# A change to a kernel

A Trainium2 kernel in raw Bass. Each change is traced through the code before it is run; then its result is given, and at the end why.

## The inputs

From the reference program:

~~~python
kernel_name = 'mk_prb_d1_jaxref_r8_f1d0d9'
~~~

The reference program's inputs, by name, type and shape:

~~~text
L0_attn_hidden_states: float32 [8, 256, 256]
L0_attn_w_qkvz: float32 [256, 12288]
L0_attn_w_ba: float32 [256, 64]
L0_attn_conv_w: float32 [8192, 1, 4]
L0_attn_dt_bias: float32 [32]
L0_attn_A_log: float32 [32]
L0_attn_norm_w: float32 [128]
L0_attn_w_out: float32 [4096, 256]
L0_ffn_W_up: float32 [1024, 256]
L0_ffn_b_up: float32 [1024]
L0_ffn_W_down: float32 [128, 1024]
L0_ffn_b_down: float32 [128]
L0_ffn_W_q: float32 [1024, 128]
L0_ffn_keys: float32 [8, 45, 2, 64]
L0_ffn_down_embed: float32 [2048, 128]
L0_ffn_up_embed: float32 [2048, 256]
~~~

## The kernel

This version passes the check below. Parts that the changes do not touch are left out, as marked.

~~~python
from contextlib import ExitStack
import numpy as np
import concourse.bass as bass
from concourse import mybir
F32 = mybir.dt.float32
U32 = mybir.dt.uint32
ALU = mybir.AluOpType
ACT = mybir.ActivationFunctionType
AX_X = mybir.AxisListType.X
P = 128
D = 256
KD = D // P
TILES = 16
HEADS = 16
R = 2
VH = HEADS * R
TASKS = 8
PASSES = 64
GROUPS = 4
C = 1024
EH = 8
LOADS = 16 * 10
NK = 45
K = 8
ROW = P + D
BL = 16
NB = P // BL
HB = BL // 2
LEVELS = [16, 32, 64]
C_ID, C_LE, C_GT, C_SU, C_EYE, C_MS = 0, 1, 2, 3, 4, 6
NC = C_MS + len(LEVELS)
def constants():
    i = np.arange(P)
    p, j = i[:, None], i[None, :]
    def level(n):
        off = (p // (2 * n) == j // (2 * n)) & (p // n == j // n + 1)
        return np.eye(P) - off
    eye = np.broadcast_to(np.eye(BL).reshape(1, BL * BL), (P, BL * BL))
    m = [np.eye(P), p <= j, p > j, p < j, eye[:, :P], eye[:, P:]] + [level(n) for n in LEVELS]
    m = np.stack([np.asarray(a, np.float32) for a in m], 1).reshape(P, NC * P)
    tail = np.zeros((P, 16), np.float32)
    tail[:, 0:8] = np.arange(8)
    return np.ascontiguousarray(np.concatenate([m, tail], 1))
def program(nc, x, wkq, wvz, ckq, cvv, woh, wba, dtb, alog, nw, wup, bup, wdn, bdn, wq, keys, table, consts, out):
    ctx = ExitStack()
    with ctx:
        def sb(name, shape, dt=F32):
            return ctx.enter_context(nc.sbuf_tensor(name, shape, dt))
        def sem(name):
            return ctx.enter_context(nc.semaphore(name))
        ps = ctx.enter_context(nc.psum_tensor("ps", [P, 8, 512], F32))
        cst = sb("cst", [P, NC * P + 16])
        acc = sb("acc", [P, TILES, D])
        xnT = sb("xnT", [P, KD, TILES * P])
        idx_all = sb("idx_all", [P, TILES, EH * K], U32)
        prob_all = sb("prob_all", [P, TILES, EH * K])
        h2_all = sb("h2_all", [P, TILES, P])
        gates = sb("gates", [P, 4, TILES, VH])
        ones = sb("ones", [P, 16])
        powers = sb("powers", [P, 16])
        nwc = sb("nwc", [P, 1])
        def mask(c, n=1):
            m = cst[:, c * P:(c + 1) * P]
            return m if n == 1 else m.unsqueeze(1).broadcast_to([P, n, P])
        ident = mask(C_ID)
        iota8 = cst[:, NC * P:NC * P + 8]
        loaded_x = sem("loaded_x")
        loaded_rest = sem("loaded_rest")
        loaded_kq = sem("loaded_kq")
        loaded_up = sem("loaded_up")
        loaded = sem("loaded")
        s_out = sem("s_out")
        arrived = sem("arrived")
        go = sem("go")
        passed = sem("passed")
        s_ones = sem("s_ones")
        zeroed = sem("zeroed")
        resumed = sem("resumed")
        gathered = sem("gathered")
        WT = P * P + P
        whole = nc.dram_tensor("whole", (3, TASKS * WT), F32, kind="Internal").ap()
        def matrices(s, g=None):
            w = whole[s].rearrange("(t e) -> t e", e=WT)[:, 0:P * P].rearrange("t (p c) -> p t c", p=P)
            return w if g is None else w[:, 4 * g:4 * g + 4, :]
        def diagonal(s):
            w = whole[s]
            return bass.AP(tensor=w.tensor, offset=w.offset, ap=[[BL * P + BL, TASKS * NB], [P, BL], [1, BL]])
        names = ("stat_v rstd_p xn_v xT_t xT_s ba_t ba_s up_t up_s h2_t q_t q_s sim_t sim_s "
                 "tr_t tr_s step_v sc_v exp_s "
                 "w_kq w_vz wo_in xb_in blocks_out blocks_in inv_out inv_in "
                 "diff_t exp_done kk_t ss_t v_t e_t x_t xt_t proj_t y0_t s_t o0_t ks_t y1_t o1_t "
                 "yt_t out_t silu_s sq_s rv_s x_s xt_s tap_s z_s S_s qs_s sumsq_s yT_s "
                 "km_v kq_v ssk_v s_v at_v e_v conv_v ys0_v r1_v ys1_v xg_v acc_v rms_v elim_v dot_v "
                 "gn_p gm_p cols_p pick_p norm_p mt_p rms_p y_p zero_p scal_step silu_e sim_v mix_v "
                 "h2_s gate_v gate_s").split()
        sm = {n: sem(n) for n in names}
        nums = [s.num for s in sm.values()]
        assert nums == list(range(nums[0], nums[0] + len(nums)))
        block = ctx.enter_context(nc.Block())
        class Step:
            def __init__(self, eng, s):
                self.eng, self.s, self.n = eng, s, 0
            def did(self, ins):
                ins.then_inc(self.s, 1)
                self.n += 1
                return self.n
            def wait(self, n=None):
                self.eng.wait_ge(self.s, self.n if n is None else n)
        per = dict(proj_t=6, diff_t=2, kk_t=2, ss_t=2, e_t=6, x_t=4, xt_t=6, v_t=3, y0_t=1, yt_t=2, s_t=1, o0_t=1, ks_t=2,
                   y1_t=1, o1_t=1, out_t=2, silu_e=1, exp_done=2, tap_s=8, x_s=4, xt_s=6, silu_s=4, sq_s=2, sumsq_s=8,
                   rv_s=8, S_s=1, qs_s=4, z_s=2, yT_s=2, dot_v=1, xg_v=4, e_v=6, conv_v=4, km_v=1, kq_v=1, ssk_v=2,
                   s_v=1, at_v=2, rms_v=1, mix_v=1, elim_v=1, ys0_v=2, ys1_v=2, r1_v=4, acc_v=2, cols_p=1, zero_p=1,
                   gn_p=1, gm_p=8, rms_p=1, y_p=8, pick_p=1, norm_p=1, mt_p=2, w_vz=32, xb_in=16, wo_in=16, w_kq=32,
                   blocks_out=32, blocks_in=16, inv_out=32, inv_in=64)
        place = {"u": 0}
        def at(name, n):
            return place["u"] * per[name] + n
        def last(name, n=None):
            return (place["u"] - 1) * per[name] + (per[name] if n is None else n)
        def end_pass(eng, n):
            eng.drain().then_inc(arrived, 1)
            eng.wait_ge(go, n + 1)
            eng.sem_inc(resumed)
        route = ExitStack()
        def rb(name, shape, dt=F32):
            return route.enter_context(nc.sbuf_tensor(name, shape, dt))
        N = 4 * P
        wup_sb = rb("wup_sb", [P, KD, C])
        wdn_sb = rb("wdn_sb", [P, C // P, P])
        wq_sb = rb("wq_sb", [P, 8 * P])
        bup_sb = rb("bup_sb", [P, C // P])
        bdn_sb = rb("bdn_sb", [P, 1])
        wba_sb = rb("wba_sb", [P, KD, 2 * VH])
        keys_sb = rb("keys_sb", [P, 8, 2 * NK])
        dt_sb = rb("dt_sb", [P, VH])
        alog_sb = rb("alog_sb", [P, VH])
        stat = rb("stat", [P, TILES, 6])
        mv = rb("mv", [P, TILES, 2])
        rstd = rb("rstd", [P, TILES])
        xn = rb("xn", [P, TILES, D])
        ba_all = rb("ba_all", [P, TILES, 2 * VH])
        hT = rb("hT", [P, C // P, N])
        h2T = rb("h2T", [P, N])
        qTg = rb("qTg", [P, 8, N])
        sim = rb("sim", [P, 4, 16 * NK])
        top = rb("top", [P, 16, K])
        topi = rb("topi", [P, 16 * K], U32)
        topf = rb("topf", [P, 16, K])
        grid = rb("grid", [P, EH, K * K])
        sc = rb("sc", [P, 4, EH, K])
        pk = rb("pk", [P, EH * K], U32)
        pki = rb("pki", [P, 2, EH * K], U32)
        pkf = rb("pkf", [P, 2, EH * K])
        hot = rb("hot", [P, 2, EH * K, K])
        ij = rb("ij", [P, 2, EH * K])
        ex = rb("ex", [P, 4 * EH, K])
# ... lines 157 to 164 left out
        xb = sb("xb", [P, KD, N])
        gn = sb("gn", [P, TASKS])
        gm = sb("gm", [P, TASKS, P])
        raw = sb("raw", [P, 2, N])
        sq = sb("sq", [P, 2, N])
# ... lines 170 to 173 left out
        DT = sb("DT", [P, TASKS, P])
        HALF = HB * BL + HB
        bk = sb("bk", [NB * TASKS, 2 * HALF])
        xr = sb("xr", [NB * TASKS, 2 * HALF])
        def rows_of(t):
            return t[:, 0:BL * BL].rearrange("n (j i) -> n j i", i=BL)
        def halves_of(t):
            return t[:, :].rearrange("n (h e) -> n h e", e=HALF)[:, :, 0:HB * BL].rearrange("n h (j i) -> n h j i", i=BL)
# ... lines 182 to 197 left out
        X = sb("X", [P, TASKS, P])
        XT = sb("XT", [P, TASKS, P])
        E = sb("E", [P, TASKS, P])
        Y = E
        RV = sb("RV", [P, TASKS, P])
        Kd = sb("Kd", [P, 2, R, P])
        S = sb("S", [P, 2, R * P])
        QS = sb("QS", [P, 2, R * P])
# ... lines 206 to 210 left out
        rows = sb("rows", [P, 16, ROW])
        h2c = sb("h2c", [P, P])
        dot = sb("dot", [P, 16])
        zc = sb("zc", [P, 2, 16])
        mix = sb("mix", [P, 2, D])
        KCH, QCH = 0, 1
        def task(b, c, r):
            return (2 * b + c) * R + r
        def half_tasks(buf, c):
            return buf[:, :, :].rearrange("p (b c r) d -> p b c r d", b=2, c=2)[:, :, c, :, :]
        @block.sync
        def _(sp):
# ... lines 223 to 238 left out
            def clear(n):
                sp.wait_ge(arrived, 4 * n + 4)
                sp.sem_inc(passed)
                sp.sem_clear(range(nums[0], nums[-1] + 1)).then_inc(go, 1)
            def load_kq(h, ready):
                sp.dma_start(Wkq[:, :, :], wkq[bass.ds(h, 1), :, :, :].rearrange("a p k c -> p (a k) c")).then_inc(ready, 16)
                sp.dma_start(cwkq[:, :, :], ckq[bass.ds(h, 1), :, :, :].rearrange("a p k c -> p (a k) c")).then_inc(ready, 16)
            def load_wo(h):
                sp.dma_start(wo[:, :, :], woh[bass.ds(h, 1), :, :, :].rearrange("a p k c -> p (a k) c")).then_inc(sm["wo_in"], 16)
            def one_pass(f, nx, b):
                if place["u"]:
# ... lines 250 to 252 left out
                if f is None:
                    load_wo((b + HEADS - 1) % HEADS)
                    return
                sp.dma_start(Wvz[:, :, :], wvz[bass.ds(f % HEADS, 1), :, :, :].rearrange("a p k c -> p (a k) c")).then_inc(sm["w_vz"], 16)
                sp.dma_start(cwv[:, :, :], cvv[bass.ds(f % HEADS, 1), :, :, :].rearrange("a p k c -> p (a k) c")).then_inc(sm["w_vz"], 16)
                sp.dma_start(xb[:, :, :], xnT[:, :, bass.ds((f // HEADS) * N, N)]).then_inc(sm["xb_in"], 16)
                if b is not None:
                    load_wo((b + HEADS - 1) % HEADS)
# ... lines 261 to 266 left out
                if f + 1 < PASSES:
                    load_kq((f + 1) % HEADS, sm["w_kq"])
                sp.wait_ge(sm["elim_v"], at("elim_v", 1))
                for s, src in enumerate((rows_of(xr), xrT[:, :, :])):
# ... lines 271 to 278 left out
                if f + 1 < PASSES:
                    sp.wait_ge(sm["w_kq"], at("w_kq", 32))
                sp.wait_ge(sm["w_vz"], at("w_vz", 32))
                sp.wait_ge(sm["xb_in"], at("xb_in", 16))
                if b is not None:
                    sp.wait_ge(sm["wo_in"], at("wo_in", 16))
            clear(0)
            load_kq(0, loaded_kq)
# ... lines 287 to 298 left out
            o = out.rearrange("(t p) d -> p t d", p=P)
            sp.wait_ge(sm["mix_v"], last("mix_v"))
            sp.wait_ge(sm["acc_v"], last("acc_v"))
            sp.dma_start(o[:, 0:TILES - 4, :], acc[:, 0:TILES - 4, :]).then_inc(s_out, 16)
            for b in range(2):
                t = TILES - 4 + 2 * b
                sp.wait_ge(sm["acc_v"], at("acc_v", b + 1))
                sp.dma_start(o[:, t:t + 2, :], acc[:, t:t + 2, :]).then_inc(s_out, 16)
            sp.wait_ge(sm["wo_in"], at("wo_in", 16))
            sp.wait_ge(s_out, 48)
        @block.tensor
        def _(pe):
            mm = pe.matmul
            def turn(g):
                pe.wait_ge(sm["xn_v"], 4 * g + 4)
                if g:
                    pe.wait_ge(sm["xT_s"], 2 * g)
                for k in range(KD):
                    for t in range(4):
                        done = pe.transpose(ps[:, k, t * P:(t + 1) * P], xn[:, 4 * g + t, k * P:(k + 1) * P], ident)
                    done.then_inc(sm["xT_t"], 1)
            def up(g):
                pe.wait_ge(sm["xT_s"], 2 * g + 2)
                for c in range(8):
                    if c >= 2:
                        pe.wait_ge(sm["up_s"], 8 * g + c - 1)
                    for k in range(KD):
                        done = mm(ps[:, 3 + c % 2, :], wup_sb[:, k, c * P:(c + 1) * P], xnT[:, k, N * g:N * g + N],
                                  start=k == 0, stop=k == KD - 1)
                    done.then_inc(sm["up_t"], 1)
# ... lines 329 to 344 left out
            def similarities(g):
                pe.wait_ge(sm["q_s"], 8 * g + 8)
                for t in range(4):
                    if g or t:
                        pe.wait_ge(sm["sim_s"], 8 * g + 2 * t)
                    for j in range(8):
                        done = mm(ps[:, 6 + j // 4, (j % 4) * 90:(j % 4) * 90 + 90], qTg[:, j, t * P:(t + 1) * P],
                                  keys_sb[:, j, :], start=True, stop=True)
                        if j % 4 == 3:
                            done.then_inc(sm["sim_t"], 1)
# ... lines 355 to 373 left out
            gall = gates[:, 3, :, :].rearrange("p t v -> p (t v)")
            mm(ps[:, 0, :], mask(C_LE), gall, start=True, stop=True).then_inc(sm["x_t"], 1)
            mm(ps[:, 1, :], mask(C_GT), gall, start=True, stop=True).then_inc(sm["x_t"], 1)
            for g in range(1, GROUPS):
                up(g)
# ... lines 379 to 381 left out
            def finish_transposes():
                for g in range(2):
                    pe.wait_ge(sm["y_p"], at("y_p", 4 * g + 4))
                    for a in range(4 * g, 4 * g + 4):
                        done = pe.transpose(ps[:, 2 + g, (a % 4) * P:(a % 4 + 1) * P], xg[:, a, :], ident)
                    done.then_inc(sm["yt_t"], 1)
            def finish_out(g):
                pe.wait_ge(sm["wo_in"], at("wo_in", 16))
                pe.wait_ge(sm["yT_s"], at("yT_s", g + 1))
                for c in range(2):
                    for r in range(R):
                        done = mm(ps[:, 2 + g, c * D:(c + 1) * D], yT[:, task(g, c, r), :], wo[:, r, :],
                                  start=r == 0, stop=r == R - 1)
                done.then_inc(sm["out_t"], 1)
            def one_pass(f, nx, back):
# ... lines 397 to 400 left out
                def projection(u):
                    bank = (7, 6, 7, 6, 7, 6)[u]
                    if u < 4:
                        w = Wkq[:, :, u * P:(u + 1) * P] if u < 2 else Wvz[:, :, (u - 2) * P:(u - 1) * P]
                        for k in range(KD):
                            done = mm(ps[:, bank, :], w[:, k, :], xnT[:, k, bass.ds(pn * N, N)], start=k == 0, stop=k == KD - 1)
                    else:
                        for t in range(2 * (u - 4), 2 * (u - 4) + 2):
                            for k in range(KD):
                                done = mm(ps[:, bank, (t % 2) * 256:(t % 2) * 256 + 256], xb[:, k, t * P:(t + 1) * P],
                                          Wvz[:, k, 2 * P:4 * P], start=k == 0, stop=k == KD - 1)
                    done.then_inc(sm["proj_t"], 1)
                def differences(g):
                    mm(ps[:, 7 - g, :], mask(C_GT), gm[:, 4 * g:4 * g + 4, :].rearrange("p a i -> p (a i)"),
                       start=True, stop=True).then_inc(sm["diff_t"], 1)
                def products(w, bank):
                    pe.wait_ge(sm["silu_s"], at("silu_s", w + 1))
                    for t in range(4):
                        done = mm(ps[:, bank, t * P:(t + 1) * P], qkv[:, KCH, t * P:(t + 1) * P],
                                  qkv[:, w, t * P:(t + 1) * P], start=True, stop=True)
                    done.then_inc(sm["kk_t"], 1)
                def squares(w, bank):
                    pe.wait_ge(sm["sq_s"], at("sq_s", w + 1))
                    for t in range(4):
                        done = mm(ps[:, bank, t:t + 1], sq[:, w, t * P:(t + 1) * P], ones[:, 0:1], start=True, stop=True)
                    done.then_inc(sm["ss_t"], 1)
                def level_E(lv):
                    src = X16 if lv == 0 else X
                    for g in range(2):
                        if lv:
                            pe.wait_ge(sm["x_s"], at("x_s", 2 * (lv - 1) + g + 1))
                        for a in range(4 * g, 4 * g + 4):
                            done = mm(ps[:, g, (a % 4) * P:(a % 4 + 1) * P], AT_b[:, a, :], src[:, a, :], start=True, stop=True)
                        done.then_inc(sm["e_t"], 1)
                def level_X(lv, g):
                    src = XT16 if lv == 0 else XT
                    if lv:
                        pe.wait_ge(sm["xt_s"], at("xt_s", 2 * (lv - 1) + g + 1))
                    pe.wait_ge(sm["e_v"], at("e_v", 2 * lv + g + 1))
                    if lv == 0 and place["u"]:
                        pe.wait_ge(sm["acc_v"], last("acc_v", g + 1))
                    if lv < len(LEVELS) - 1:
                        for a in range(4 * g, 4 * g + 4):
                            done = mm(ps[:, 2 + g, (a % 4) * P:(a % 4 + 1) * P], src[:, a, :], E[:, a, :], start=True, stop=True)
                        done.then_inc(sm["x_t"], 1)
                    if lv == 0 and place["u"] and g == 0:
                        pe.wait_ge(sm["qs_s"], last("qs_s"))
                    if lv == 0:
                        pe.wait_ge(sm["xg_v"], at("xg_v", 2))
                    for a in range(4 * g, 4 * g + 4):
                        done = mm(ps[:, 4 + g, (a % 4) * P:(a % 4 + 1) * P], E[:, a, :], src[:, a, :], start=True, stop=True)
                    done.then_inc(sm["xt_t"], 1)
                def four(bank, c, lhs, rhs):
                    for b in range(2):
                        for r in range(R):
                            a, o = task(b, c, r), (2 * b + r) * P
                            done = mm(ps[:, bank, o:o + P], lhs(b, r, a), rhs[:, a, :], start=True, stop=True)
                    return done
                if not back:
                    pe.wait_ge(loaded_kq, 32)
                    pe.wait_ge(sm["gm_p"], at("gm_p", 8))
                if place["u"] and front:
                    pe.wait_ge(sm["gm_p"], last("gm_p"))
                    pe.wait_ge(sm["z_s"], last("z_s", 1))
                if front:
                    differences(0)
                if place["u"] and front:
                    pe.wait_ge(sm["z_s"], last("z_s"))
                if front:
                    differences(1)
                if place["u"]:
                    pe.wait_ge(sm["inv_in"], last("inv_in"))
                    pe.wait_ge(sm["ys1_v"], last("ys1_v"))
                if back:
                    level_E(0)
                if place["u"] and front:
                    pe.wait_ge(sm["w_kq"], last("w_kq"))
                if front:
                    pe.wait_ge(sm["exp_done"], at("exp_done", 1))
                    projection(0)
                if back:
                    level_X(0, 0)
                    level_X(0, 1)
                    level_E(1)
                if front:
                    pe.wait_ge(sm["exp_done"], at("exp_done", 2))
                    products(0, 6)
                    pe.wait_ge(sm["tap_s"], at("tap_s", 2))
                    squares(0, 7)
                    pe.wait_ge(sm["km_v"], at("km_v", 1))
                    projection(1)
                if back:
                    level_X(1, 0)
                    level_X(1, 1)
                    level_E(2)
                    for t in range(4):
                        for r in range(R):
                            o = ((t % 2) * R + r) * P
                            done = pe.transpose(ps[:, 2 + t // 2, o:o + P], qkv_b[:, 2 + r, t * P:(t + 1) * P], ident)
                        if t % 2:
                            done.then_inc(sm["v_t"], 1)
                    pe.wait_ge(sm["e_v"], at("e_v", 5))
                    for b in range(2):
                        done = pe.transpose(ps[:, 0, b * P:(b + 1) * P], qkv_b[:, KCH, 2 * b * P:(2 * b + 1) * P], ident)
# ... lines 505 to 513 left out
                if front:
                    pe.wait_ge(sm["w_vz"], at("w_vz", 32))
                    pe.wait_ge(sm["kq_v"], at("kq_v", 1))
                    projection(2)
# ... lines 518 to 525 left out
                if back:
                    pe.wait_ge(sm["ys0_v"], at("ys0_v", 2))
                    four(0, 0, lambda b, r, a: Kd[:, b, r, :], Y).then_inc(sm["s_t"], 1)
                    if place["u"]:
                        pe.wait_ge(sm["mt_p"], last("mt_p"))
                    four(4, 0, lambda b, r, a: MT_b[:, a, :], Y).then_inc(sm["o0_t"], 1)
                    finish_out(0)
                if front:
                    pe.wait_ge(sm["xb_in"], at("xb_in", 16))
                    pe.wait_ge(sm["tap_s"], at("tap_s", 6))
                    projection(4)
# ... lines 537 to 565 left out
        def _(act):
            A = act.activation
            def take_turned(g):
                for k in range(KD):
                    act.wait_ge(sm["xT_t"], 2 * g + k + 1)
                    A(xnT[:, k, N * g:N * g + N], ps[:, k, :], ACT.Copy).then_inc(sm["xT_s"], 1)
            def take_up(g):
                if g:
                    act.wait_ge(sm["h2_t"], g)
                for c in range(8):
                    act.wait_ge(sm["up_t"], 8 * g + c + 1)
                    A(hT[:, c, :], ps[:, 3 + c % 2, :], ACT.Silu, bias=bup_sb[:, c:c + 1]).then_inc(sm["up_s"], 1)
            def take_hidden(g):
                act.wait_ge(sm["h2_t"], g + 1)
                if g:
                    act.wait_ge(sm["tr_t"], g)
                A(h2T[:, :], ps[:, 5, :], ACT.Identity, bias=bdn_sb[:, 0:1]).then_inc(sm["h2_s"], 1)
            def take_query(g):
                if g:
                    act.wait_ge(sm["sim_t"], 8 * g)
                for j in range(8):
                    act.wait_ge(sm["q_t"], 8 * g + j + 1)
                    A(qTg[:, j, :], ps[:, 3 + j % 2, :], ACT.Copy).then_inc(sm["q_s"], 1)
                act.wait_ge(sm["tr_t"], g + 1)
                A(h2_all[:, 4 * g:4 * g + 4, :], ps[:, 2, :].rearrange("p (t c) -> p t c", t=4), ACT.Copy).then_inc(sm["tr_s"], 1)
            def take_similarities(g):
                for t in range(4):
                    if g:
                        act.wait_ge(sm["sim_v"], 4 * (g - 1) + t + 1)
                    for hf in range(2):
                        act.wait_ge(sm["sim_t"], 8 * g + 2 * t + hf + 1)
                        A(sim[:, t, hf * 360:hf * 360 + 360], ps[:, 6 + hf, 0:360], ACT.Copy).then_inc(sm["sim_s"], 1)
            def exponentials(g):
                act.wait_ge(sm["sc_v"], g + 1)
                A(ex[:, :, :], ex[:, :, :], ACT.Exp).then_inc(sm["exp_s"], 1)
# ... lines 601 to 612 left out
            act.wait_ge(sm["gate_v"], 1)
            A(gt[1][:, :, :], gt[0][:, :, :], ACT.Abs).then_inc(sm["scal_step"], 1)
            act.wait_ge(sm["scal_step"], 1)
            A(gt[2][:, :, :], gt[1][:, :, :], ACT.Exp, scale=-1.0).then_inc(sm["gate_s"], 1)
            A(aexp[:, :], alog_sb[:, :], ACT.Exp, scale=0.5).then_inc(sm["gate_s"], 1)
# ... lines 618 to 630 left out
            def squares(c):
                for b in range(2):
                    for r in range(R):
                        a = task(b, c, r)
                        A(yT[:, a, :], xg[:, a, :], ACT.Square, accum_out=sumsq[:, a:a + 1]).then_inc(sm["sumsq_s"], 1)
            def finish():
                for g in range(2):
                    act.wait_ge(sm["yt_t"], at("yt_t", g + 1))
                    A(yT[:, 4 * g:4 * g + 4, :], ps[:, 2 + g, :].rearrange("p (a i) -> p a i", a=4), ACT.Copy, scale=nwc[:, 0:1]).then_inc(sm["yT_s"], 1)
            def one_pass(nx, front, back):
                qkv, z = qkv2[nx], z2[nx]
                knorm_b, cols_b = knorm2[1 - nx], cols2[1 - nx]
                def take(u):
# ... lines 644 to 646 left out
                    if u == 2:
                        act.wait_ge(sm["w_vz"], at("w_vz", 32))
                    if u >= 2:
                        act.wait_ge(sm["conv_v"], at("conv_v", u - 1))
# ... lines 651 to 656 left out
                def silu(u):
                    act.wait_ge(sm["conv_v"], at("conv_v", u + 1))
                    A(qkv[:, u, :], qkv[:, u, :], ACT.Silu).then_inc(sm["silu_s"], 1)
                    if u < 2:
                        act.wait_ge(sm["silu_s"], at("silu_s", u + 1))
                        A(sq[:, u, :], qkv[:, u, :], ACT.Square).then_inc(sm["sq_s"], 1)
                def silu_z(n):
                    act.wait_ge(sm["proj_t"], at("proj_t", 5 + n))
                    A(z[:, 2 * n:2 * n + 2, :], ps[:, 7 - n, :].rearrange("p (t c) -> p t c", t=2), ACT.Silu).then_inc(sm["z_s"], 1)
                def four_tiles(dst, g, bank):
                    return A(dst[:, 4 * g:4 * g + 4, :], ps[:, bank, :].rearrange("p (a i) -> p a i", a=4), ACT.Copy)
                def take_X(lv, g):
                    act.wait_ge(sm["x_t"], at("x_t", 2 * lv + g + 1))
                    four_tiles(X, g, 2 + g).then_inc(sm["x_s"], 1)
                def take_XT(lv, g):
                    act.wait_ge(sm["xt_t"], at("xt_t", 2 * lv + g + 1))
                    four_tiles(XT, g, 4 + g).then_inc(sm["xt_s"], 1)
                if place["u"]:
                    act.wait_ge(sm["mt_p"], last("mt_p"))
                for g in range(2 if front else 0):
                    act.wait_ge(sm["diff_t"], at("diff_t", g + 1))
                    A(DT[:, 4 * g:4 * g + 4, :], ps[:, 7 - g, :].rearrange("p (a i) -> p a i", a=4), ACT.Exp).then_inc(sm["exp_done"], 1)
                if back:
                    act.wait_ge(sm["dot_v"], at("dot_v", 1))
                    A(zc[:, 1, :], zc[:, 0, :], ACT.Silu).then_inc(sm["silu_e"], 1)
                if place["u"]:
                    act.wait_ge(sm["ks_t"], last("ks_t"))
                if place["u"] and front:
                    act.wait_ge(sm["w_kq"], last("w_kq"))
                if front:
                    take(0)
# ... lines 688 to 705 left out
                if place["u"]:
                    act.wait_ge(sm["norm_p"], last("norm_p"))
                if back:
                    for t in range(4):
# ... lines 710 to 722 left out
                if back:
                    finish()
                if front:
                    take(3)
# ... lines 727 to 731 left out
                    silu_z(0)
                if back:
                    act.wait_ge(sm["ks_t"], at("ks_t", 2))
                    for b in range(2):
                        for r in range(R):
                            a = task(b, 1, r)
                            A(QS[:, b, r * P:(r + 1) * P], ps[:, 5, (2 * b + r) * P:(2 * b + r + 1) * P], ACT.Copy,
                              scale=cols_b[:, 1, a:a + 1]).then_inc(sm["qs_s"], 1)
                    act.wait_ge(sm["out_t"], at("out_t", 2))
                    act.wait_ge(sm["xg_v"], at("xg_v", 4))
                    squares(0)
                if front:
                    silu(3)
                    silu_z(1)
            place["u"] = 0
            one_pass(0, True, False)
            end_pass(act, 1)
            for n in range(PASSES):
                place["u"] = n
                one_pass(1 - n % 2, n + 1 < PASSES, True)
            place["u"] = PASSES
            act.wait_ge(sm["xg_v"], at("xg_v", 2))
            squares(1)
            finish()
        @block.gpsimd
        def _(pool):
            pool.memset(ones[:, :], 1.0).then_inc(s_ones, 1)
            pool.memset(keys_sb[:, :, :], 0.0).then_inc(s_ones, 1)
            pool.memset(powers[:, 0:12], -0.5).then_inc(s_ones, 1)
            pool.memset(powers[:, 12:16], 0.5).then_inc(s_ones, 1)
            pool.wait_ge(s_ones, 4)
            minus_half, both = powers[:, 0:8], powers[:, 8:16]
            pool.wait_ge(loaded_x, 32)
            for k, (a, b) in enumerate(((0, 4), (4, TILES))):
                pool.wait_ge(sm["stat_v"], k + 1)
                pool.tensor_tensor(rstd[:, a:b], rstd[:, a:b], powers[:, 0:b - a], ALU.pow).then_inc(sm["rstd_p"], 1)
            end_pass(pool, 0)
            def finish():
                pool.wait_ge(sm["rms_v"], at("rms_v", 1))
                pool.tensor_tensor(rms[:, :], rms[:, :], minus_half, ALU.pow).then_inc(sm["rms_p"], 1)
                pool.wait_ge(sm["rms_p"], at("rms_p", 1))
                for a in range(TASKS):
                    pool.tensor_scalar(xg[:, a, :], xg[:, a, :], rms[:, a:a + 1], None, ALU.mult).then_inc(sm["y_p"], 1)
            def gate_sums(f, calls=1):
                pool.tensor_copy(gn[:, :].rearrange("p (t r) -> p t r", t=4),
                                 gates[:, 3, bass.ds(4 * (f // HEADS), 4), bass.ds(R * (f % HEADS), R)]).then_inc(sm["gn_p"], 1)
                pool.wait_ge(sm["gn_p"], at("gn_p", calls))
                for a in range(TASKS):
                    pool.tensor_scalar(gm[:, a, :], mask(C_LE), gn[:, a:a + 1], None, ALU.mult).then_inc(sm["gm_p"], 1)
            def picks(f):
                pool.tensor_copy(pick[:, :], idx_all[:, bass.ds(f // 4, 1), bass.ds((f % 4) * 16, 16)].rearrange("p a c -> p (a c)"))\
                    .then_inc(sm["pick_p"], 1)
            def gather(k0):
                pool.wait_ge(sm["pick_p"], at("pick_p", 1))
                for k in range(k0, k0 + K // 2):
                    for s in range(2):
                        m = K * s + k
                        pool.indirect_dma_start(rows[:, m, :], None, table[:, :],
                                                bass.IndirectOffsetOnAxis(ap=pick[:, m:m + 1], axis=0)).then_inc(gathered, 16)
            def one_pass(f, nx, n):
                if f is None:
                    finish()
                    return
                hn, pn = f % HEADS, f // HEADS
                if place["u"]:
                    pool.wait_ge(sm["qs_s"], last("qs_s"))
                    pool.wait_ge(sm["inv_out"], last("inv_out"))
                pool.tensor_copy(cols2[nx][:, :, :].rearrange("p q (t r) -> p q t r", t=4),
                                 gates[:, 0:3, bass.ds(4 * pn, 4), bass.ds(R * hn, R)]).then_inc(sm["cols_p"], 1)
                pool.tensor_copy(xr[:, 0:BL * BL], cst[0:NB * TASKS, C_EYE * P:(C_EYE + 2) * P]).then_inc(sm["zero_p"], 1)
                pool.wait_ge(sm["diff_t"], at("diff_t", 2))
                if f + 1 < PASSES:
                    gate_sums(f + 1, 2 if n is None else 1)
                if n is not None:
                    pool.wait_ge(sm["e_v"], at("e_v", 3))
                picks(f)
                pool.tensor_copy(h2c[:, :], h2_all[:, bass.ds(f // 4, 1), :].rearrange("p a c -> p (a c)"))
                gather(0)
                if n is not None:
                    finish()
                    pool.wait_ge(sm["mix_v"], at("mix_v", 1))
                gather(K // 2)
                pool.wait_ge(sm["ssk_v"], at("ssk_v", 2))
                pool.tensor_tensor(norm2[nx][:, :], ss[:, :, :].rearrange("p w t -> p (w t)"), both, ALU.pow).then_inc(sm["norm_p"], 1)
                pool.wait_ge(sm["exp_done"], at("exp_done", 2))
                pool.wait_ge(sm["kq_v"], at("kq_v", 1))
                for g in range(2):
                    pool.tensor_tensor(MT2[nx][:, 4 * g:4 * g + 4, :].rearrange("p (t r) i -> p t r i", r=R),
                                       kq[:, 2 * g:2 * g + 2, :].unsqueeze(2).broadcast_to([P, 2, R, P]),
                                       DT[:, 4 * g:4 * g + 4, :].rearrange("p (t r) i -> p t r i", r=R), ALU.mult).then_inc(sm["mt_p"], 1)
            place["u"] = 0
            gate_sums(0)
            for buf in (X16, XT16):
                pool.memset(buf[:, :, :], 0.0).then_inc(zeroed, 1)
            pool.memset(xg[:, :, :], 0.0).then_inc(zeroed, 1)
            pool.memset(sumsq[:, :], 0.0).then_inc(zeroed, 1)
            pool.memset(QS[:, :, :], 0.0).then_inc(zeroed, 1)
            pool.memset(z2[1][:, :, :], 0.0).then_inc(zeroed, 1)
            pool.memset(norm2[1][:, :], 0.0).then_inc(zeroed, 1)
            pool.wait_ge(zeroed, 7)
            one_pass(0, 0, None)
            end_pass(pool, 1)
            for n in range(PASSES):
                place["u"] = n
                one_pass(n + 1 if n + 1 < PASSES else None, 1 - n % 2, n)
            place["u"] = PASSES
            finish()
            pool.wait_ge(gathered, 256 * PASSES)
        @block.vector
        def _(dve):
            V = dve
            dve.wait_ge(loaded_x, 32)
            dve.wait_ge(s_ones, 4)
            def search(st, tile):
                t = tile % 4
                dve.wait_ge(sm["sim_s"], 2 * tile + 2)
                sims = [sim[:, t, NK * a:NK * a + NK] for a in range(16)]
                for a in range(16):
                    st.did(V.max(top[:, a, :], sims[a]))
                st.wait()
                for a in range(16):
                    ins = V.max_index(topi[:, K * a:K * a + K], top[:, a, :], sims[a])
                    if a == 15:
                        ins.then_inc(sm["sim_v"], 1)
                    else:
                        st.did(ins)
                st.did(V.tensor_tensor(grid[:, :, :].rearrange("p h (a b) -> p h a b", a=K),
                                       top[:, 0:EH, :].unsqueeze(3).broadcast_to([P, EH, K, K]),
                                       top[:, EH:16, :].unsqueeze(2).broadcast_to([P, EH, K, K]), ALU.add))
                st.wait()
                dve.wait_ge(sm["sim_v"], tile + 1)
                st.did(V.tensor_copy(topf[:, :, :].rearrange("p a k -> p (a k)"), topi[:, :]))
                for h in range(EH):
# ... lines 865 to 874 left out
                for s in range(2):
                    st.did(V.tensor_tensor(hot[:, s, :, :], iota8.unsqueeze(1).broadcast_to([P, EH * K, K]),
                                           pkf[:, s, :].unsqueeze(2).broadcast_to([P, EH * K, K]), ALU.is_equal))
                st.wait()
                for s in range(2):
                    v = hot[:, s, :, :].rearrange("p (h k) m -> p h k m", h=EH)
                    st.did(V.tensor_tensor(v, v, topf[:, EH * s:EH * s + EH, :].unsqueeze(2).broadcast_to([P, EH, K, K]), ALU.mult))
                st.wait()
                st.did(V.tensor_reduce(ij[:, :, :].rearrange("p s m -> p (s m)"),
# ... lines 884 to 887 left out
            def differences(st):
                scv = sc[:, :, :, :].rearrange("p t h k -> p (t h) k")
                V.tensor_tensor(ex[:, :, :], scv, scv[:, :, 0:1].broadcast_to([P, 4 * EH, K]), ALU.subtract).then_inc(sm["sc_v"], 1)
            def weights(st, g):
                dve.wait_ge(sm["exp_s"], g + 1)
                st.did(V.tensor_reduce(den[:, :], ex[:, :, :], AX_X, ALU.add))
                st.wait()
                st.did(V.reciprocal(den[:, :], den[:, :]))
                st.wait()
                st.did(V.tensor_tensor(prob_all[:, 4 * g:4 * g + 4, :].rearrange("p t (h k) -> p (t h) k", h=EH), ex[:, :, :],
                                       den[:, :].unsqueeze(2).broadcast_to([P, 4 * EH, K]), ALU.mult))
            st = Step(dve, sm["step_v"])
            for n, (a, b) in enumerate(((0, 4), (4, TILES))):
# ... lines 901 to 915 left out
            dve.wait_ge(sm["ba_s"], 2)
            V.tensor_tensor(av, ba_all[:, :, VH:2 * VH], dt_sb[:, :].unsqueeze(1).broadcast_to([P, TILES, VH]), ALU.add).then_inc(sm["gate_v"], 1)
            dve.wait_ge(sm["gate_s"], 2)
            st.did(V.tensor_scalar(s2, e, 2.0, None, ALU.add))
# ... lines 920 to 935 left out
            st.wait()
            st.did(V.tensor_tensor(pl, pl, aexp[:, :].unsqueeze(1).broadcast_to([P, TILES, VH]), ALU.mult))
            st.wait()
            st.did(V.tensor_scalar(pl, pl, 1e19, None, ALU.min))
            st.wait()
            st.did(V.tensor_tensor(pl, pl, aexp[:, :].unsqueeze(1).broadcast_to([P, TILES, VH]), ALU.mult))
            st.wait()
            V.tensor_scalar(gates[:, 3, :, :], pl, -1.0, -120.0, ALU.mult, ALU.max).then_inc(sm["gate_v"], 1)
# ... lines 944 to 952 left out
            def mean_square():
                dve.wait_ge(sm["sumsq_s"], at("sumsq_s", 4))
                V.tensor_scalar(rms[:, :], sumsq[:, :], 1.0 / P, 1e-6, ALU.mult, ALU.add).then_inc(sm["rms_v"], 1)
            def add_outputs(last_p):
                for b in range(2):
                    dve.wait_ge(sm["out_t"], at("out_t", b + 1))
                    o = acc[:, bass.ds(4 * last_p + 2 * b, 2), :].rearrange("p a d -> p (a d)")
                    V.tensor_tensor(o, o, ps[:, 2 + b, :], ALU.add).then_inc(sm["acc_v"], 1)
            def gated(c, src, rq, z):
                for b in range(2):
                    t = 2 * b + c
                    V.scalar_tensor_tensor(out=xg[:, R * t:R * t + R, :].rearrange("p r d -> p (r d)"), in0=src[:, b * 256:b * 256 + 256],
                                           scalar=rq[:, t:t + 1], in1=z[:, t, :], op0=ALU.mult, op1=ALU.mult).then_inc(sm["xg_v"], 1)
            def second_outputs(st, nx):
                qs = QS[:, :, :].rearrange("p b d -> p (b d)")
                st.did(V.tensor_tensor(qs, ps[:, 4, :], qs, ALU.add))
                st.wait()
                gated(1, qs, rq2[nx], z2[nx])
            def one_pass(nx, n, st, front=True):
# ... lines 972 to 974 left out
                def level(lv, g):
                    dve.wait_ge(sm["e_t"], at("e_t", 2 * lv + g + 1))
                    V.tensor_tensor(E[:, 4 * g:4 * g + 4, :], ps[:, g, :].rearrange("p (a i) -> p a i", a=4), mask(C_MS + lv, 4), ALU.mult)\
                        .then_inc(sm["e_v"], 1)
                def tap(u, d):
# ... lines 980 to 991 left out
                def triangle(g):
                    dve.wait_ge(sm["exp_done"], at("exp_done", g + 1))
                    for a in range(4 * g, 4 * g + 4):
                        st.did(V.scalar_tensor_tensor(out=AT[:, a, :], in0=km[:, a // R, :], scalar=scol[:, a:a + 1], in1=DT[:, a, :],
                                                      op0=ALU.mult, op1=ALU.mult))
                    st.wait()
                    V.tensor_tensor(AT[:, 4 * g:4 * g + 4, :], AT[:, 4 * g:4 * g + 4, :], mask(C_ID, 4), ALU.add).then_inc(sm["at_v"], 1)
                def expert_dot(k):
                    st.did(V.tensor_tensor_reduce(out=rows[:, k, 0:P], in0=rows[:, k, 0:P], in1=h2c[:, :], scale=1.0, scalar=0.0,
                                                  op0=ALU.mult, op1=ALU.add, accum_out=dot[:, k:k + 1]))
                def expert_mix(k0, k1):
# ... lines 1003 to 1016 left out
                def eliminate(j0, j1):
                    x, b = halves_of(xr), halves_of(bk)
                    for j in range(j0, j1):
# ... lines 1020 to 1022 left out
                        if j:
                            st.wait(last_row[0])
                        made = st.did(V.tensor_tensor(o, b[:, :, j, j + 1:HB].unsqueeze(3).broadcast_to(shape),
                                                      x[:, :, j:j + 1, 0:m].broadcast_to(shape), ALU.mult))
                        st.wait(made)
                        v = x[:, :, j + 1:HB, 0:m]
                        last_row[0] = st.did(V.tensor_tensor(v, v, o, ALU.subtract))
                def lower_products():
                    x, b = rows_of(xr), rows_of(bk)
                    st.wait(last_row[0])
                    last_row[0] = st.did(V.tensor_tensor(prod[:, :, :, :],
                                                         b[:, 0:HB, HB:BL].rearrange("n k i -> n i k").unsqueeze(2).broadcast_to([NB * TASKS, HB, HB, HB]),
                                                         x[:, 0:HB, 0:HB].rearrange("n k c -> n c k").unsqueeze(1).broadcast_to([NB * TASKS, HB, HB, HB]),
                                                         ALU.mult))
                def lower_sums():
                    st.wait(last_row[0])
                    last_row[0] = st.did(V.tensor_reduce(low[:, :, :], prod[:, :, :, :], AX_X, ALU.add))
                def lower_scaled():
                    x = rows_of(xr)
                    st.wait(last_row[0])
                    last_row[0] = st.did(V.tensor_tensor(prod[:, :, :, :],
                                                         x[:, HB:BL, HB:BL].unsqueeze(2).broadcast_to([NB * TASKS, HB, HB, HB]),
                                                         low[:, :, :].rearrange("n k c -> n c k").unsqueeze(1).broadcast_to([NB * TASKS, HB, HB, HB]),
                                                         ALU.mult))
                def lower_block():
                    x = rows_of(xr)
                    st.wait(last_row[0])
                    last_row[0] = st.did(V.tensor_reduce(x[:, HB:BL, 0:HB], prod[:, :, :, :], AX_X, ALU.add, negate=True))
                def strict_part():
                    dve.wait_ge(sm["kk_t"], at("kk_t", 1))
                    V.tensor_tensor(km[:, :, :], ps[:, 6, :].rearrange("p (t i) -> p t i", t=4), mask(C_SU, 4), ALU.mult).then_inc(sm["km_v"], 1)
                    dve.wait_ge(sm["ss_t"], at("ss_t", 1))
                    V.tensor_scalar(ss[:, 1, :], ps[:, 7, 0:4], 1e-6, None, ALU.add).then_inc(sm["ssk_v"], 1)
                    dve.wait_ge(sm["ssk_v"], at("ssk_v", 1))
                    st.did(V.reciprocal(rk2[:, :], ss[:, 1, :]))
                    dve.wait_ge(sm["cols_p"], at("cols_p", 1))
                    st.did(V.tensor_scalar(neg[:, :], cols[:, 1, :], -1.0, None, ALU.mult))
                    st.wait()
                    V.tensor_tensor(scol[:, :].rearrange("p (t r) -> p t r", t=4), cols[:, 0, :].rearrange("p (t r) -> p t r", t=4),
                                    rk2[:, :].unsqueeze(2).broadcast_to([P, 4, R]), ALU.mult).then_inc(sm["s_v"], 1)
                    dve.wait_ge(sm["s_v"], at("s_v", 1))
                    dve.wait_ge(sm["km_v"], at("km_v", 1))
                    triangle(0)
                    triangle(1)
                def causal_part():
                    dve.wait_ge(sm["kk_t"], at("kk_t", 2))
                    V.tensor_tensor(kq[:, :, :], ps[:, 7, :].rearrange("p (t i) -> p t i", t=4), mask(C_LE, 4), ALU.mult).then_inc(sm["kq_v"], 1)
                    dve.wait_ge(sm["ss_t"], at("ss_t", 2))
                    V.tensor_scalar(ss[:, 0, :], ps[:, 6, 0:4], float(P), P * 1e-6, ALU.mult, ALU.add).then_inc(sm["ssk_v"], 1)
                def scaled_y(c, bank, ready, done):
                    dve.wait_ge(sm[ready], at(ready, 1))
                    for b in range(2):
                        a = task(b, c, 0)
                        V.tensor_tensor(Y[:, a:a + R, :], ps[:, bank, b * 256:b * 256 + 256].rearrange("p (r d) -> p r d", r=R),
                                        scol_b[:, a:a + R].unsqueeze(2).broadcast_to([P, R, P]), ALU.mult).then_inc(sm[done], 1)
                taps, sums, last_row = {}, [0, 0], [0]
                if back:
                    total = acc[:, bass.ds(n // 4, 1), :].rearrange("p a d -> p (a d)")
                    dve.wait_ge(gathered, 256 * n + 256)
                    for k in range(16):
                        expert_dot(k)
                    st.wait()
                    pr = prob_all[:, bass.ds(n // 4, 1), bass.ds((n % 4) * 16, 16)].rearrange("p a c -> p (a c)")
                    V.tensor_tensor(zc[:, 0, :], dot[:, :], pr, ALU.mult).then_inc(sm["dot_v"], 1)
                    if place["u"]:
                        dve.wait_ge(sm["o1_t"], last("o1_t"))
                        dve.wait_ge(sm["qs_s"], last("qs_s"))
                        dve.wait_ge(sm["z_s"], last("z_s"))
                        dve.wait_ge(sm["norm_p"], last("norm_p"))
                        dve.wait_ge(sm["mt_p"], last("mt_p"))
                    second_outputs(st, nx)
                    level(0, 0)
                    level(0, 1)
                    dve.wait_ge(sm["silu_e"], at("silu_e", 1))
                    expert_mix(0, 3)
                if front:
                    for d in (1, 2, 3):
                        tap(0, d)
                if back:
                    expert_mix(3, 4)
                    level(1, 0)
                    level(1, 1)
                if front:
                    strict_part()
                if back:
                    mean_square()
                if front:
                    for d in (1, 2, 3):
                        tap(1, d)
                if back:
                    level(2, 0)
                    level(2, 1)
                    expert_mix(4, 6)
                if front:
                    causal_part()
                if back:
                    expert_mix(6, 8)
                    st.wait()
                    V.tensor_tensor(total, mix[:, 0, :], mix[:, 1, :], ALU.add).then_inc(sm["mix_v"], 1)
                if front:
                    dve.wait_ge(sm["blocks_in"], at("blocks_in", 16))
                    dve.wait_ge(sm["zero_p"], at("zero_p", 1))
                    eliminate(0, 4)
                if back:
# ... lines 1127 to 1158 left out
            place["u"] = 0
            V.tensor_scalar(ps[:, 4, :], mask(C_ID, 4), 0.0, None, ALU.mult)
            one_pass(0, None, Step(dve, sm["step_v"]))
            end_pass(dve, 1)
# ... lines 1163 to 1172 left out
def kernel(**inputs):
# ... lines 1174 to 1177 left out
    B, SEQ, _ = a["L0_attn_hidden_states"].shape
    cwt = a["L0_attn_conv_w"][:, 0, :]
    KDIM = HEADS * P
# ... lines 1181 to 1204 left out
    aps = [nc.dram_tensor(n, v.shape, mybir.dt.from_np(v.dtype), kind="ExternalInput").ap() for n, v in arrays.items()]
    out = nc.dram_tensor("out", (B * SEQ, D), F32, kind="ExternalOutput").ap()
# ... lines 1207 to 1210 left out
~~~

## The check

Each version is built for the chip and then run in the instruction-level simulator with its race detector on. The run must end, and the outputs must be finite and agree with the reference within bounds. A version can fail by a data race, a semaphore race, a deadlock, NaN or inf, wrong values, a read of memory that it has not written, or a refusal by the build. The simulator fills memory that was never written with NaN and refuses most reads of bytes that still belong to an earlier tile.

## Change 1, to the kernel above

~~~diff
--- before.py
+++ after.py
@@ -110,7 +110,7 @@
                    y1_t=1, o1_t=1, out_t=2, silu_e=1, exp_done=2, tap_s=8, x_s=4, xt_s=6, silu_s=4, sq_s=2, sumsq_s=8,
                    rv_s=8, S_s=1, qs_s=4, z_s=2, yT_s=2, dot_v=1, xg_v=4, e_v=6, conv_v=4, km_v=1, kq_v=1, ssk_v=2,
                    s_v=1, at_v=2, rms_v=1, mix_v=1, elim_v=1, ys0_v=2, ys1_v=2, r1_v=4, acc_v=2, cols_p=1, zero_p=1,
-                   gn_p=1, gm_p=8, rms_p=1, y_p=8, pick_p=1, norm_p=1, mt_p=2, w_vz=32, xb_in=16, wo_in=16, w_kq=32,
+                   gn_p=1, gm_p=2, rms_p=1, y_p=8, pick_p=1, norm_p=1, mt_p=2, w_vz=32, xb_in=16, wo_in=16, w_kq=32,
                    blocks_out=32, blocks_in=16, inv_out=32, inv_in=64)
         place = {"u": 0}
         def at(name, n):
@@ -458,7 +458,7 @@
                     return done
                 if not back:
                     pe.wait_ge(loaded_kq, 32)
-                    pe.wait_ge(sm["gm_p"], at("gm_p", 8))
+                    pe.wait_ge(sm["gm_p"], at("gm_p", 2))
                 if place["u"] and front:
                     pe.wait_ge(sm["gm_p"], last("gm_p"))
                     pe.wait_ge(sm["z_s"], last("z_s", 1))
@@ -772,12 +772,14 @@
                 pool.wait_ge(sm["rms_p"], at("rms_p", 1))
                 for a in range(TASKS):
                     pool.tensor_scalar(xg[:, a, :], xg[:, a, :], rms[:, a:a + 1], None, ALU.mult).then_inc(sm["y_p"], 1)
+            zero = pool.to_reg(0.0)
             def gate_sums(f, calls=1):
                 pool.tensor_copy(gn[:, :].rearrange("p (t r) -> p t r", t=4),
                                  gates[:, 3, bass.ds(4 * (f // HEADS), 4), bass.ds(R * (f % HEADS), R)]).then_inc(sm["gn_p"], 1)
                 pool.wait_ge(sm["gn_p"], at("gn_p", calls))
-                for a in range(TASKS):
-                    pool.tensor_scalar(gm[:, a, :], mask(C_LE), gn[:, a:a + 1], None, ALU.mult).then_inc(sm["gm_p"], 1)
+                for g in range(2):
+                    pool.affine_select(gm[:, 4 * g:4 * g + 4, :], gn[:, 4 * g:4 * g + 4].unsqueeze(2).broadcast_to([P, 4, P]),
+                                       [[0, 4], [1, P]], ALU.is_ge, zero, base=0, channel_multiplier=-1).then_inc(sm["gm_p"], 1)
             def picks(f):
                 pool.tensor_copy(pick[:, :], idx_all[:, bass.ds(f // 4, 1), bass.ds((f % 4) * 16, 16)].rearrange("p a c -> p (a c)"))\
                     .then_inc(sm["pick_p"], 1)
@@ -803,12 +805,12 @@
                 if f + 1 < PASSES:
                     gate_sums(f + 1, 2 if n is None else 1)
                 if n is not None:
+                    finish()
                     pool.wait_ge(sm["e_v"], at("e_v", 3))
                 picks(f)
                 pool.tensor_copy(h2c[:, :], h2_all[:, bass.ds(f // 4, 1), :].rearrange("p a c -> p (a c)"))
                 gather(0)
                 if n is not None:
-                    finish()
                     pool.wait_ge(sm["mix_v"], at("mix_v", 1))
                 gather(K // 2)
                 pool.wait_ge(sm["ssk_v"], at("ssk_v", 2))
~~~

### Trace

1. Hunks in order.
 - `per["gm_p"]` goes 8 to 2.
 - PE's first-pass wait becomes `at("gm_p", 2)`.
 - A register `zero` is made on Pool. `gate_sums` replaces eight `tensor_scalar` by two `affine_select`, reading `gn` [P,4] broadcast to [P,4,P] and writing half of `gm`; cst's C_LE is no longer read there.
 - In the steady pass `finish()` moves ahead of `wait_ge(e_v, 3)`, `picks`, the `h2c` copy and `gather(0)`.

2. Counts of gm_p at the start. `gate_sums(0)` makes 2. PE with `not back`, u=0, waits 2, so both halves of `gm` are complete before `differences(0)`. Pool then waits `diff_t` 2 and calls `gate_sums(1, 2)`, making 4. Does that later increment confuse PE's wait? The second pair depends on diff_t, which follows PE's wait; each wait is met only by the intended increments.

3. Counts after the clear. `end_pass(pool, 1)` drains, then clear resets gm_p to 0 with `gm` for task group 1 in place. At u=0 PE does not wait, covered by the go barrier. Pool at u=0 waits diff_t 2, then `gate_sums(2)` makes 2. PE at u=1 waits `last("gm_p")` = 0*2+2 = 2. At u=30 PE waits 60, and Pool passes 0..29 made 60. At u=62, the last front pass, PE waits 124; Pool at u=61 runs f=62, f+1=63 < 64, giving 124. At u=62, f=63 creates none and nobody asks.

4. Values: is the selected triangle the right one? C_LE is `p <= j`. The predicate is base 0 + (-1)*p + 0*a + 1*j >= 0, that is j >= p. Kept elements are gn[p,a], others 0. At p=0 all columns stay; at p=127 only j=127. The old product with a 0/1 mask gave the same numbers up to the sign of zero, which the sum in `differences` does not turn into a visible change.

5. Operands. Output is SBUF fp32 [P,4,P], input SBUF with a zero step in its last dim, and the pattern sizes 4 and 128 match both. Partitions come from dim 0. No PSUM is touched, as Pool requires. The fill is a register created once, inside Pool's block before the calls, and not rewritten. The Trainium skill does not say how this instruction takes its fill, so some build risk remains there; no printed line contradicts it.

6. `gn` hazards. The copy to `gn` is followed by `wait_ge(gn_p, at("gn_p", calls))`, so the selects read finished data. Could the next copy overtake a select's read? Before it Pool waits `diff_t`, whose differences follow PE's gm_p wait covering both selects. The same chain orders PE's reads of `gm` before the new writes.

7. Moved `finish()`: can it form a cycle? It waits rms_v n+1. DVE reaches `mean_square` after `second_outputs`, levels 0 and 1, and `strict_part`. Its `gathered` wait is 256n+256. Pool's initial pass gave 256, and each pass u=n gathers for n+1, so pass n's wait needs only gathers from before pass n. At n=0 that is 256, at n=40 10496, both already issued. No need for the delayed `gather(0)`.

8. Other Pool inputs to that chain: `strict_part` asks cols_p, incremented before `finish()`. exp_done needs diff_t, which PE gets from earlier gm. DVE's norm_p and mt_p waits are `last`. `sumsq_s` 8n+4 comes from squares of column 1, whose call is in the left-out ACT lines; `squares` reads xg and no gather product. PE's `finish_transposes` wants y_p, now issued sooner. Printed waits show no cycle.

9. Does the move expose xg? `rms_v` follows the sumsq wait, hence follows `gated(1)` and ACT's square reads on the column being closed. That wait still stands inside `finish`, with rms_p before the eight scalings. The old e_v wait was not its guard: DVE issues e_v 6n+3 before rms_v anyway.

10. Does the move expose `rows`, `pick` or `h2c`? `wait_ge(e_v, at("e_v", 3))` still precedes all three. DVE's level(1,0) follows `expert_mix(3,4)`, so k=0..3 are consumed; the dots on `h2c` finished by `st.wait()`. The second gather still waits mix_v. With f None the early branch is unchanged.

11. Forecast: the count rescaling is consistent and the triangle is equal. The riskiest new access is the two selects overwriting `gm`, closed by `pool.wait_ge(sm["diff_t"], at("diff_t", 2))`; residual doubt lies in the fill register and left-out lines. A pass is expected.

Verdict before the run: it passes the check (chance of passing: 85 in 100).

### Result

The version failed with a data race.

~~~text
RaceCondition: Single-core race (core 0)
READ(h2c) without proper synchronization with prior op WRITE(h2c) which is Pool instruction #63, but this READ is only synchronized with Pool instructions through #62.
Prior Instruction I-22079 :  PL TensorCopy out=[dt.float32@h2c_set:[[128, 128], [1, 128]]] in=[dt.float32@h2_all_set:[[2048, 128], [1, 128]]] 
Current Instruction I-28653 : DVE TENSOR_TENSOR_REDUCE wait:S[gathered]>=512 out=[dt.float32@rows_set:[[6144, 128], [1, 128]], dt.float32@dot_set:[[16, 128], [1, 1]]] in=[dt.float32@rows_set:[[6144, 128], [1, 128]], dt.float32@h2c_set:[[128, 128], [1, 128]], 0, 1] isa_opcode=174 verify=True op_name=TENSOR_TENSOR_REDUCE rd1_en=True subdim=0 shape=CustomDveShape.TTSS imm2=0.0 row=1 perf_max=0 stateful=False 
~~~

## Why change 1 failed

Another version passed the same check. Against the failing version:

~~~diff
--- before.py
+++ after.py
@@ -91,7 +91,7 @@
                  "diff_t exp_done kk_t ss_t v_t e_t x_t xt_t proj_t y0_t s_t o0_t ks_t y1_t o1_t "
                  "yt_t out_t silu_s sq_s rv_s x_s xt_s tap_s z_s S_s qs_s sumsq_s yT_s "
                  "km_v kq_v ssk_v s_v at_v e_v conv_v ys0_v r1_v ys1_v xg_v acc_v rms_v elim_v dot_v "
-                 "gn_p gm_p cols_p pick_p norm_p mt_p rms_p y_p zero_p scal_step silu_e sim_v mix_v "
+                 "h2c_p gn_p gm_p cols_p pick_p norm_p mt_p rms_p y_p zero_p scal_step silu_e sim_v mix_v "
                  "h2_s gate_v gate_s").split()
         sm = {n: sem(n) for n in names}
         nums = [s.num for s in sm.values()]
@@ -110,7 +110,7 @@
                    y1_t=1, o1_t=1, out_t=2, silu_e=1, exp_done=2, tap_s=8, x_s=4, xt_s=6, silu_s=4, sq_s=2, sumsq_s=8,
                    rv_s=8, S_s=1, qs_s=4, z_s=2, yT_s=2, dot_v=1, xg_v=4, e_v=6, conv_v=4, km_v=1, kq_v=1, ssk_v=2,
                    s_v=1, at_v=2, rms_v=1, mix_v=1, elim_v=1, ys0_v=2, ys1_v=2, r1_v=4, acc_v=2, cols_p=1, zero_p=1,
-                   gn_p=1, gm_p=2, rms_p=1, y_p=8, pick_p=1, norm_p=1, mt_p=2, w_vz=32, xb_in=16, wo_in=16, w_kq=32,
+                   h2c_p=1, gn_p=1, gm_p=2, rms_p=1, y_p=8, pick_p=1, norm_p=1, mt_p=2, w_vz=32, xb_in=16, wo_in=16, w_kq=32,
                    blocks_out=32, blocks_in=16, inv_out=32, inv_in=64)
         place = {"u": 0}
         def at(name, n):
@@ -808,7 +808,7 @@
                     finish()
                     pool.wait_ge(sm["e_v"], at("e_v", 3))
                 picks(f)
-                pool.tensor_copy(h2c[:, :], h2_all[:, bass.ds(f // 4, 1), :].rearrange("p a c -> p (a c)"))
+                pool.tensor_copy(h2c[:, :], h2_all[:, bass.ds(f // 4, 1), :].rearrange("p a c -> p (a c)")).then_inc(sm["h2c_p"], 1)
                 gather(0)
                 if n is not None:
                     pool.wait_ge(sm["mix_v"], at("mix_v", 1))
@@ -1081,6 +1081,8 @@
                 if back:
                     total = acc[:, bass.ds(n // 4, 1), :].rearrange("p a d -> p (a d)")
                     dve.wait_ge(gathered, 256 * n + 256)
+                    if place["u"]:
+                        dve.wait_ge(sm["h2c_p"], last("h2c_p"))
                     for k in range(16):
                         expert_dot(k)
                     st.wait()
~~~

`h2c` is filled by a Pool `tensor_copy` that carries no increment. DVE reads it in `expert_dot` behind only `dve.wait_ge(gathered, 256 * n + 256)`; the message's 512 is n=1, so the copy comes from Pool's pass u=0. `gathered` comes from DMAs issued after `pick_p` was met, which likely is the "#62" of the message (the `picks` copy just before). It proves nothing about #63.

Before the move, `finish()` followed the copy and stood before `gather(K // 2)`. In it Pool waits `rms_p`, which an instruction after the copy increments, so the second half of the gathers, and with it the full `gathered` count, was issued only after the copy had finished. Its `y_p` increments also reached PE (`finish_transposes`), then ACT (`yT_s`), then `out_t`, on which DVE's `add_outputs` waits. That second chain likely covered the copy as well; the call itself is in left-out lines. After the move, `rms_p` and `y_p` both precede the copy. DVE's `norm_p` and `mt_p` waits stand behind the dots.

The repair adds `.then_inc(sm["h2c_p"], 1)` and a wait for `last("h2c_p")`, which is 1 at u=1. That orders the access and is a cure. At u=0 the drain in `end_pass(pool, 1)` covers the first copy.

The deciding rule, that a sync must reach the writing instruction, comes from the message. The Trainium skill (GPSIMD engine reference) says completion of a Pool instruction does not hold back the next one and that cores run apart. The DMA latency leaves much time, so chip harm is possible but unclear; not run.

The trace in hindsight. Step 10 asked the right question, "Does the move expose `rows`, `pick` or `h2c`?", but tested only one direction: whether Pool may overwrite them, closed by the `e_v` wait. The read after the write was never tested. Step 7 counted `gathered` correctly (256 at n=0, 10496 at n=40) and stopped at whether the wait can be met, not at what it proves.

The printed code showed it: the `h2c` copy has no `.then_inc`, `gather` itself waits only `pick_p` (the `mix_v` wait before the second call concerns DVE), and DVE's first wait in the pass is `gathered`. Listing the increments of Pool's compute instructions after the copy in that pass gives only `norm_p` and `mt_p` in the new order, and DVE waits for both after the dots. The old order also had `rms_p` and `y_p` there. Step 9 looked at what guarded `xg`, not at what `finish()` guarded for others.

Step 11 therefore named the wrong riskiest access: the `gm` overwrite is ordered. The counts of `gm_p` in steps 2 and 3 hold on recount.

To carry over. When a block with increments moves ahead of a Pool write that has none, find which later increment carried that write to its reader on another engine. Of the issuing engine's compute, a DMA semaphore waited on by the reader covers only what the DMA's issue had itself waited for or drained, not the copy issued just before it.
